# A change to a kernel

A Trainium2 kernel in raw Bass. Each change is traced through the code before it is run; then its result is given, and at the end why.

## The inputs

From the reference program:

~~~python
kernel_name = 'mk_gnn_preln_d4_gnn_r16_0a44e4'
~~~

The reference program's inputs, by name, type and shape:

~~~text
x: float32 [6250, 128]
src: int32 [200000]
dst: int32 [200000]
edge_type_8: int32 [200000]
edge_weight1: float32 [200000, 1]
L0_gnn_W: float32 [128, 256]
L0_gnn_b: float32 [128]
L1_gnn_W1: float32 [128, 128]
L1_gnn_b1: float32 [128]
L1_gnn_W2: float32 [128, 1]
L1_gnn_b2: float32 [1]
L1_gnn_W4: float32 [128, 128]
L1_gnn_b4: float32 [128]
L2_gnn_Wp: float32 [128, 128]
L2_gnn_bp: float32 [128]
L2_gnn_Wl: float32 [128, 128]
L2_gnn_bl: float32 [128]
L2_gnn_Wr: float32 [128, 128]
L3_gnn_weight: float32 [8, 128, 128]
L3_gnn_loop_weight: float32 [128, 128]
~~~

## The kernel

This version passes the check below. Parts that the changes do not touch are left out, as marked.

~~~python
import concourse.bass as bass
from concourse import mybir
from concourse.alu_op_type import AluOpType as ALU
from contextlib import ExitStack
import itertools
ACT = mybir.ActivationFunctionType
AXX = mybir.AxisListType.X
F32, I32, U32, BF16 = mybir.dt.float32, mybir.dt.int32, mybir.dt.uint32, mybir.dt.bfloat16
P = 128
TPG = 4
WIN = 64
CH = 4
NSLOT = 10
HP_SLOT = 7
HP_FIRST = 5
H3_SLOT = 5
NONE = 4
NONE_F = 3
PACK = 2
PACK_SHARE = 1168 / 1563
LATE_OUT, LATE_TURN, LATE_ADD = 4, 5, 3
BUNDLE = 128
SPARE_COLS = 8
OFF_LOAD = 8
PACKS3 = ((4, 36, 2), (2, 76, 2), (1, 148, 2), (1, 244, 3))
SLOTS3, NQ3 = 16, 3
HEAD_END, HEAD_WIN, HEAD_SPAN, HEAD_BATCH = 90, 16, 11, 4
SPAN = 108
MARGIN = 64
H3 = 3 * 128 + 4
MULTIPLY_STEP = 7
H_FIRST, H_VECTOR = 4, 4
KEYS3_TURNS = {3: "keys3_rows", 6: "keys3_spread", 9: "keys3_keys", 13: "keys3_total", 15: "keys3_outside"}
EARLY = 2
NQS = 7
NSR = 7
NQS_TURNED = 3
N_PREP = 25
WEIGHTS_ROUND, EDGES_ROUND = 4, 5
EPS_LN, EPS_NORM = 1e-5, 1e-12
class Sem:
    def __init__(self, handle):
        self.handle, self.value = handle, 0
    def up(self, by=1):
        self.value += by
        return self.value
def gnn_program(nc, ins, out):
# ... lines 48 to 52 left out
    nb = -(-n_nodes // P)
    npad = nb * P
    nt = -(-n_edges // P)
    ng = -(-nt // TPG)
# ... lines 57 to 84 left out
    nth = HEAD_END * TPG
# ... lines 86 to 121 left out
        bundles3.append([k for k in range(k0, min(len(packs3), k0 + SLOTS3 // w)) if packs3[k][2] == w])
# ... lines 123 to 137 left out
    with ExitStack() as ctx:
        def sb(name, shape, dt=F32):
            return ctx.enter_context(nc.sbuf_tensor(name, shape, dt))
        def sem(name):
            return Sem(ctx.enter_context(nc.semaphore(name)))
        def dram(name, shape, dt=F32):
            return nc.dram_tensor(name, shape, dt, kind="Internal").ap()
# ... lines 145 to 149 left out
        parked = [dram("parked_rel", (P, nr * P), U32), dram("parked_wt", (P, nr * P))]
# ... lines 151 to 165 left out
        rows_at = [rows[:, k, :, :] for k in range(NSLOT)]
# ... lines 167 to 176 left out
        third = sb("third", [P, nb * H3 // 2])
        h3 = third[:, :].bitcast(BF16).rearrange("p (b f) -> p b f", f=H3)
        cut = [0]
        for words in (3 * TPG * P, 2 * TPG * P, 2 * P):
            cut.append(cut[-1] + words)
        hp_at = [spare[:, k * hp_words:(k + 1) * hp_words] for k in range(HP_FIRST)]
        hp_at += [third[:, cut[3] + k * hp_words:cut[3] + (k + 1) * hp_words] for k in range(HP_SLOT - HP_FIRST)]
        cut.append(cut[3] + (HP_SLOT - HP_FIRST) * hp_words)
        hT_early = third[:, cut[4]:cut[4] + CH * P]
        stage2_early = third[:, cut[4] + CH * P:cut[4] + 2 * CH * P].rearrange("p (b f) -> p b f", f=P)
        assert cut[4] + 2 * CH * P <= nb * H3 // 2
        rows_hp = [v.rearrange("p (t f) -> p t f", f=2 * P + 1) for v in hp_at]
        dst_bc = third[:, cut[0]:cut[1]].rearrange("p (s e) -> p s e", s=3)
        onehT = third[:, cut[1]:cut[2]].rearrange("p (s e) -> p s e", s=2)
        pwin = third[:, cut[2]:cut[3]].rearrange("p (s f) -> p s f", s=2)
        idx_rel = third[:, 0:rblk].bitcast(U32)
        wt = third[:, rblk:2 * rblk]
# ... lines 194 to 211 left out
        hT = turned_words[:, 0:2 * CH * P].rearrange("p (s e) -> p s e", s=2)
# ... lines 213 to 220 left out
        col_node3 = sb("col_node3", [SLOTS3, len(bundles3)])
        base3_int = sb("base3_int", [1, len(bundles3)], I32)
        n_inside3 = sb("n_inside3", [P, 1])
        outside3 = sb("outside3", [1, 1], I32)
        key = sb("key", [P, npt])
        key3 = key[:, 0:nth]
        rest0 = key[:, 0:2 * CH * P].rearrange("p (s b f) -> p s b f", s=2, f=P)
        wsum = sb("wsum", [BUNDLE, P + 2])
        gsum = sb("gsum", [P, P + 2])
        sum3 = wsum[:, 0:P]
        out3 = gsum[0:SLOTS3, 0:P]
        oneh = sb("oneh", [P, NONE_F, TPG, P])
        oneh_words = oneh[:, :, :, :].rearrange("p s t w -> p (s t w)")
# ... lines 234 to 270 left out
        ps = [ctx.enter_context(nc.psum_tensor(f"ps{i}", [P, 512], F32)) for i in range(8)]
# ... lines 272 to 285 left out
        s_h = sem("s_h")
        s_tr = sem("s_tr")
        s_hT = sem("s_hT")
        s_mm = sem("s_mm")
        s_node = sem("s_node")
        s_relu = sem("s_relu")
        s_tab = [sem(f"s_tab{i}") for i in range(3)]
        s_tabh = sem("s_tabh")
        s_zero = sem("s_zero")
        s_row = [sem(f"s_row{i}") for i in range(max(NSLOT, HP_SLOT))]
# ... lines 296 to 303 left out
        s_diff = sem("s_diff")
# ... lines 305 to 310 left out
        s_pair = sem("s_pair")
# ... lines 312 to 314 left out
        s_pack = sem("s_pack")
        s_wev = sem("s_wev")
        s_turn = sem("s_turn")
        s_wlo = sem("s_wlo")
        s_place = sem("s_place")
        s_off = sem("s_off")
        s_key3 = sem("s_key3")
        s_key3T = sem("s_key3T")
        s_idx3 = sem("s_idx3")
        s_iota3 = sem("s_iota3")
        s_pair3 = sem("s_pair3")
        s_count3 = sem("s_count3")
        s_cev3 = sem("s_cev3")
# ... lines 328 to 344 left out
        s_sub = sem("s_sub")
# ... lines 346 to 351 left out
        gen_sems = [{k: ctx.enter_context(nc.semaphore(f"g{layer}_{k}")) for k in
# ... lines 353 to 380 left out
        tiles = [min(TPG, nt - g * TPG) for g in range(ng)]
# ... lines 382 to 384 left out
        def bcast(v, m):
            return v[:, :].unsqueeze(1).to_broadcast([P, m, P])
        def rows_of(tab, c, m):
            return tab[c * P:(c + m) * P, :].rearrange("(b p) f -> p b f", p=P)
        plan = []
# ... lines 390 to 399 left out
        def take_bank():
            k = turn_at["first"] + turn_at["bank"] % turn_at["of"]
            while k in bank_held:
                assert len(bank_held) < 6
                turn_at["bank"] += 1
                k = turn_at["first"] + turn_at["bank"] % turn_at["of"]
            turn_at["bank"] += 1
            bank_held.add(k)
            return k, bank_free.get(k)
        def give_bank(k, sem, n):
            bank_held.remove(k)
            bank_free[k] = (sem, n)
        def node_up(count=1):
            return s_node.up(count)
        def x_up(c, count=1):
            x_now[c] = s_node.up(count)
            return x_now[c]
        def plan_turn(c, m, slot):
            tr, hT = s_tr.up(), s_hT.up()
            plan.append(("turn", dict(c=c, m=m, slot=slot, h=h_at[c], pst=pst_free.get(slot, 0), tr=tr,
                                      hT_free=hT_free.get(slot, 0), hT=hT)))
            pst_free[slot] = hT
            hT_at[c] = hT
            h_tr[c] = tr
        def plan_self_mm(layer, c, m, slot):
            k, free = take_bank()
            mm = s_mm.up()
            hT_free[slot] = mm
            plan.append(("self_mm", dict(layer=layer, c=c, m=m, slot=slot, hT=hT_at[c], bank=k, free=free, mm=mm)))
            return k, mm
# ... lines 430 to 445 left out
        def plan_split(layer, c, m, ready, slot=None):
# ... lines 447 to 462 left out
        def plan_splits(todo):
            parts = [plan_split(2, c, m, split_ready[c], k % 3) for k, (c, m) in enumerate(todo)]
            for k in range(len(parts) + 2):
                for j in (k, k - 1, k - 2):
                    if 0 <= j < len(parts):
                        next(parts[j])
                yield
# ... lines 470 to 472 left out
        def plan_affine(c, m):
            n_aff[c] = s_aff.up()
            plan.append(("ln_affine", dict(c=c, m=m, nmr=n_nmr[c], x=max(x_now[c], h_read.get(c, 0)), tr=h_tr[c],
                                           pack=h_pack["n"], store=list(h_kept))))
        def plan_stats(layer, i, c, m):
            plan.append(("ln_stats", dict(layer=layer, i=i, c=c, m=m, x=x_now.get(c, 0), stats=s_ln.up(), aggr=s_ln.up(),
                                          std=s_std.up())))
            std = s_std.value
            yield
            plan.append(("ln_scale", dict(c=c, m=m, std=std, recip=s_ln.up(), nmr=s_ln.up())))
            n_nmr[c] = s_ln.value
        def plan_pre(layer, i, c, m, early=False):
# ... lines 485 to 549 left out
        def plan_late_self(layer):
            for i, (c, m) in enumerate(chunks):
                slot = EARLY if layer == 1 else i % 2
                plan_turn(c, m, slot)
                yield
                k, mm = plan_self_mm(layer, c, m, slot)
                yield
                plan_self_add(layer, i, c, m, k, mm)
                yield
# ... lines 559 to 624 left out
        def plan_chunk(layer, i, c, m, added=0, gen=0, early=False):
            yield from plan_post(layer, i, c, m, added, gen)
            if layer < 3:
                yield from plan_pre(layer + 1, i, c, m, early)
        def rounds(chains):
            chains, running = list(chains), []
            while chains or running:
                if chains:
                    running.append(chains.pop(0))
                running = [r for r in running if next(r, "end") != "end"]
                yield
        def interleave(chains):
            for _ in rounds(chains):
                pass
        def plan_edges_in():
            plan.append(("edges_f32", dict(last=s_prep.up(4))))
            n_flt = s_prep.value
            yield
            for v in range(len(edge_maps)):
                for b0 in range(0, nr, CH):
                    k, free = take_bank()
                    turned_at, copied = s_prepT.up(), s_prep.up()
                    plan.append(("edges_turn", dict(v=v, b0=b0, m=min(CH, nr - b0), bank=k, free=free, flt=n_flt,
                                                    turned=turned_at, copied=copied)))
                    give_bank(k, s_prep, copied)
                    yield
# ... lines 651 to 683 left out
        slot_free = {slot: (s_park, s_park.value) for slot in range(H3_SLOT)}
        taken = set()
        n_scat_head = {}
        def plan_heads(rel):
            slot_free.clear()
            n_copy, n_put, tails = {}, {}, []
            plan.append(("heads_begin", dict(tabh=s_tabh.value, node=s_node.value)))
            def scatter(g, one, row):
                e = head_of[g]
                first, last = g == heads[e][0], g == heads[e][-1]
# ... lines 694 to 705 left out
            def finish(k):
                members = head_batches[k]
                n_rel_h[k] = s_hrel.up()
                bank = members[-1] % 3
                plan.append(("rels_h", dict(half=k % 2, n=len(members), bank=bank, copy=n_copy[members[-1]])))
                yield
                for j, e in enumerate(members):
                    plan.append(("add_h", dict(e=e, j=j, bank=bank, rel=n_rel_h[k], add=s_add.value)))
                    s_add.up()
                n_put[members[-1]] = s_add.value
# ... lines 716 to 735 left out
        def plan_edges(layer):
# ... lines 737 to 741 left out
            sums = 2 if layer < 2 else 1
            n_row, n_one, n_scat = {}, {}, {}
            if layer == 3:
                n_scat.update(n_scat_head)
                added_before = s_add.value
            n_bc, n_pw, n_oneT, n_expand, n_hid, n_z, n_gate = ({} for _ in range(7))
            def gather(g):
                if g in n_row:
                    return
                sl = g % slots
                n_row[g] = s_row[sl].up(16 * tiles[g])
                plan.append(("gather", dict(layer=layer, g=g, slot=sl, free=slot_free.get(sl))))
            def onehot(g):
                n_one[g] = s_one.up()
                plan.append(("onehot", dict(layer=layer, g=g, scat=n_scat.get(g - (NONE if layer in (0, 2) else NONE_F), 0),
                                            gate=n_gate.get(g, 0))))
            n_group, n_gturn, n_gadd = {}, {}, {}
            tails, far_tails = [], {}
            def scatter(g):
# ... lines 761 to 763 left out
                first, last = g == g_bundles[v][0], g == g_bundles[v][-1]
                banks = 3 if layer == 3 else 2
                if first:
                    for _ in far_tails.pop(v - banks, ()):
                        pass
                plan.append(("scatter", dict(layer=layer, g=g, v=v, slot=g % slots, sums=sums, one=n_one[g], row=n_row[g],
                                             first=first, last=last, add=n_gadd.get(v - banks, added_before if layer == 3 else 0))))
                if last:
                    far_tails[v] = (finish3 if layer == 3 else finish_far)(v, n_scat[g])
                    tails.append(far_tails[v])
            def finish_far(v, scat):
                st = dict(layer=layer, v=v, sums=sums, scat=scat, lo=s_glo.up(), free=n_gturn.get(v - 1, 0))
                if layer != 1:
                    st["mid"], st["hi"] = s_gev.up(), s_gev.up()
                plan.append(("far_out", st))
                n_gturn[v] = s_gturn.up()
                yield
                plan.append(("far_turn", st))
                yield
                plan.append(("far_add", dict(v=v, sums=sums, turn=n_gturn[v], add=s_add.value)))
                n_gadd[v] = s_add.up()
            def finish3(v, scat):
                yield
                plan.append(("far3_add", dict(v=v, scat=scat, add=s_add.value)))
                n_gadd[v] = s_add.up()
# ... lines 789 to 822 left out
                def compare(i):
                    n_pair[i] = s_pair.up()
                    plan.append(("pair", dict(i=i, w=width_of[i // PACK], count=n_cnt.get(i - nqs, 0), pair=n_pair[i])))
# ... lines 826 to 878 left out
                def load(u):
                    plan.append(("load", dict(u=u, pack=n_pk.get(u - 2, 0), store=list(h_store))))
                    s_cld[u % 2].up(16)
# ... lines 882 to 959 left out
            def fetch_window(g):
                v = g_bundle_of[g]
                first = g == g_bundles[v][0]
                n_bc[g] = s_bc[g % 3].up(16)
                if first:
                    n_pw[v] = s_pw[v % 2].up(16)
                plan.append(("fetch_window", dict(g=g, v=v, first=first, oneT=n_oneT.get(g - 3, 0),
                                                  expand=n_expand.get(g_bundles[v - 2][-1], 0) if v > 1 else 0)))
            def onehot_t(g):
                n_oneT[g] = s_oneT.up()
                plan.append(("onehot_t", dict(g=g, bc=n_bc[g], expand=n_expand.get(g - 2, 0))))
            def expand(g):
                v = g_bundle_of[g]
                n_expand[g] = s_expand.up()
                plan.append(("expand", dict(g=g, v=v, oneT=n_oneT[g], pw=n_pw[v], hid=n_hid.get(g - 2, 0))))
            def hidden(g):
                n_hid[g] = s_hid.up()
                plan.append(("hidden", dict(g=g, slot=g % slots, expand=n_expand[g], row=n_row[g], diff=s_diff.up(),
                                            z=n_z.get(g - 2, 0))))
            def gates(g):
                n_z[g], n_gate[g] = s_z.up(), s_gate.up()
                plan.append(("gates", dict(g=g, hid=n_hid[g], z=n_z[g], gate=n_gate.get(g - 2, 0), one=n_one.get(g - 2, 0))))
            plan.append(("edges_begin", dict(layer=layer, tabh=s_tabh.value, tab=[s.value for s in s_tab], node=s_node.value,
                                             relu=s_relu.value, hT=s_hT.value, mm=s_mm.value, h=s_h.value, sub=s_sub.value,
                                             lo=s_lo.value)))
            if layer == 0:
                for g in range(g0, min(g0 + H3_SLOT, ng)):
                    gather(g)
                s_zero.up(3)
                n_cleared = s_zero.value
# ... lines 990 to 1015 left out
            if layer == 2:
                keys3 = dict(rows=s_key3.up(), spread=s_key3T.up(), total=s_key3T.up(), heads=s_key3.up(4))
                plan.append(("keys3", keys3))
            dense3_left = layer == 3
            for turn in range(turns):
                tails[:] = [tail for tail in tails if next(tail, "end") != "end"]
                for behind, step in steps:
                    if 0 <= turn - behind < ng - g0:
                        step(g0 + turn - behind)
                free = not dense3_left and next(self_steps, "end") == "end"
                for waiting, n_ready in ((by_group, first_bundle + len(n_gadd)), (by_pack, len(n_added))):
                    if free and waiting and len(running) < (0, 1, 2, 2)[layer] and n_ready >= waiting[0][0]:
                        _, i, c, m = waiting.pop(0)
# ... lines 1029 to 1067 left out
            elif layer == 1:
                plan.append(("edges_end", dict(scat=s_scat.value, store=list(h_store), mm=s_mm.value)))
        def plan_general(layer, sums, g0):
            plan.append(("general", dict(layer=layer, sums=sums, g0=g0, add=s_add.value, gen=s_gen.up(),
                                         tab=[s.value for s in s_tab])))
        for layer in range(4):
# ... lines 1074 to 1079 left out
                def relations():
                    for k in range(len(chains) + 1):
                        if k < len(chains):
                            next(chains[k])
                            yield k
                        if k:
                            for _ in chains[k - 1]:
                                yield k
                            yield k
                turn_at["first"], turn_at["of"] = 0, 3
                made = iter(chains)
                def some_h(count):
                    for chain in itertools.islice(made, count):
                        next(chain)
                def step_updates():
                    for chain in updates:
                        next(chain, None)
# ... lines 1097 to 1114 left out
        tables = ((tab_h3[0], idx_src), (tab_hp, idx_src), (tab_h3[1], idx_src), (tab_rel, idx_rel))
# ... lines 1116 to 1120 left out
        def outside_flag(eng, layer):
            flag = outside3 if layer == 3 else outside
            return eng.value_load(flag[0:1, 0:1], min_val=0, max_val=n_edges + (npt + nth) * P)
        def general_vector(e, layer, sums, lo, hi, in_packs):
            q = gen_sems[layer]
            idx = tables[layer][1]
            with e.Fori(lo, hi) as g:
# ... lines 1128 to 1162 left out
                with e.Fori(0, nb) as b:
# ... lines 1164 to 1168 left out
                    if layer in (1, 3):
                        e.tensor_tensor(out=gen_one, in0=gen_one, in1=gen_wt[:, :].unsqueeze(2).to_broadcast([P, TPG, P]),
                                        op=ALU.mult)
                    e.drain().then_inc(q["one"], 1)
                    e.wait_ge(q["scat"], done + 1)
                    a = acc[:, 0:sums, bass.ds(b * P, P)]
# ... lines 1175 to 1177 left out
        def general_gpsimd(e, layer):
            q = gen_sems[layer]
            table = tables[layer][0]
            with e.Fori(0, ng) as g:
                e.wait_ge(q["idx"], g + 1)
                e.sem_inc(q["seen"])
                for t in range(TPG):
                    e.indirect_dma_start(out=gen_to[layer][:, t, 0:table.shape[1]], out_offset=None, in_=table[:, :],
                                         in_offset=bass.IndirectOffsetOnAxis(ap=gen_idx[:, t:t + 1], axis=0)
                                         ).then_inc(q["row"], 16)
                for t in range(TPG if layer == 1 else 0):
                    e.indirect_dma_start(out=gen_pd[:, t, :], out_offset=None, in_=tab_pb[:, :],
                                         in_offset=bass.IndirectOffsetOnAxis(ap=gen_tgt[:, t:t + 1], axis=0)
                                         ).then_inc(q["prow"], 16)
        def general_scalar(e, layer):
            q = gen_sems[layer]
            with e.Fori(0, ng) as g:
                e.wait_ge(q["z"], g + 1)
                e.activation(gate[:, 0, :], zed[:, 0, :], ACT.Sigmoid, bias=b2[:, 0:1]).then_inc(q["gate"], 1)
        def general_tensor(e, layer, sums):
            q = gen_sems[layer]
            at = P if layer == 1 else 0
            with e.Fori(0, ng) as g:
                e.wait_ge(q["row"], (g + 1) * (16 * TPG))
                e.sem_inc(q["seen"])
                with e.Fori(0, nb) as b:
                    e.wait_ge(q["one"], g * nb + b + 1)
                    for t in range(TPG):
                        last = e.matmul(gen_bank[:, 0:P], gen_rows[layer][:, t, at:at + P], gen_one[:, t, :], start=t == 0, stop=t == TPG - 1)
                    for t in range(TPG if sums == 2 else 0):
                        last = e.matmul(gen_bank[:, P:2 * P], ones[:, :], gen_one[:, t, :], start=t == 0, stop=t == TPG - 1)
                    last.then_inc(q["scat"], 1)
        def sync_program(sp):
            sp.wait_ge(s_pad.handle, n_pad)
            for i, (c, m) in enumerate(chunks):
                full = m - 1 if c + m == nb else m
                if full:
                    sp.dma_start(x[:, c:c + full, :], x_in[c * P:(c + full) * P, :].rearrange("(b p) f -> p b f", p=P)
                                 ).then_inc(s_xin[i].handle, 16)
                if c + m == nb:
# ... lines 1218 to 1230 left out
            for kind, st in plan:
# ... lines 1232 to 1235 left out
                elif kind == "park":
                    sp.wait_ge(s_prep.handle, st["turned"])
                    sp.dma_start(parked[0][:, :], turned_rel).then_inc(s_park.handle, 16)
                    sp.dma_start(parked[1][:, :], turned_wt).then_inc(s_park.handle, 16)
                    sp.wait_ge(s_rows.handle, win["rows"])
                    for k in range(off_rows):
# ... lines 1242 to 1250 left out
                elif kind == "load":
                    u = st["u"]
                    if st["pack"]:
                        sp.wait_ge(s_pack.handle, st["pack"])
                    for k in range(2):
                        sp.wait_ge(s_cst[k].handle, st["store"][k])
                    sp.dma_start(counts[:, u % 2, :, :].rearrange("p q w -> p (q w)"), cnt_d[u, :, :]
                                 ).then_inc(s_cld[u % 2].handle, 16)
                elif kind == "keys3":
                    sp.wait_ge(s_park.handle, s_park.value)
                    sp.wait_ge(s_count.handle, s_count.value)
                    sp.dma_start(tmp_words[:, 0:nt3].bitcast(U32), parked[0][:, 0:nt3]).then_inc(s_idx3.handle, 16)
                    sp.dma_start(idx_head, parked[0][:, nt3:nth]).then_inc(s_idxh.handle, 16)
                elif kind == "late":
                    sp.wait_ge(s_pack.handle, st["pack"])
                    sp.wait_ge(s_park.handle, s_park.value)
                    sp.dma_start(idx_rel, parked[0][:, :]).then_inc(s_late.handle, 16)
                    sp.dma_start(wt, parked[1][:, :]).then_inc(s_late.handle, 16)
                    sp.dma_start(wrel.rearrange("p (r o) -> p r o", r=n_rel),
                                 ins["L3_gnn_weight"].rearrange("r i o -> i r o")).then_inc(s_late.handle, 16)
                elif kind == "ln_h" and st["layer"] == 1:
                    c, m = st["c"], st["m"]
                    sp.wait_ge(s_h.handle, st["h"])
                    sp.dma_start(rows_of(tab_hp[:, P:2 * P], c, m), h[:, c:c + m, :]).then_inc(s_tabh.handle, 16)
                elif kind == "ln_h" and st["layer"] == 3:
                    c, m = st["c"], st["m"]
                    sp.wait_ge(s_h.handle, st["h"])
                    sp.dma_start(rows_of(tab_pb, c, m), h[:, c:c + m, :]).then_inc(s_tabh.handle, 16)
                elif kind == "split_lo":
# ... lines 1280 to 1283 left out
                elif kind == "p_out":
                    c, m, slot = st["c"], st["m"], st["slot"]
                    sp.wait_ge(s_relu.handle, st["relu"])
                    sp.dma_start(rows_of(tab_hp[:, 0:P], c, m), stage[:, slot, 0:m, :]).then_inc(s_tab[slot].handle, 16)
                    sp.wait_ge(s_pb.handle, st["pb"])
                    sp.dma_start(rows_of(tab_pb, c, m), stage2[:, slot, 0:m, :]).then_inc(s_tab[slot].handle, 16)
                elif kind == "rel":
                    b, sl = st["b"], st["sl"]
                    rel_rows = tab_rel.rearrange("(n r) f -> n (r f)", r=n_rel)
                    sp.wait_ge(s_relu.handle, st["relu"])
                    sp.wait_ge(s_node.handle, st["node"])
                    sp.dma_start(rel_rows[b * P:(b + 1) * P, :], stage_rel[:, sl, :]).then_inc(s_tab[sl].handle, 16)
                elif kind == "edges_begin" and st["layer"] == 2:
                    sp.wait_ge(s_tabh.handle, st["tabh"])
                    sp.wait_ge(s_hT.handle, st["hT"])
                    sp.wait_ge(s_sub.handle, st["sub"])
                    sp.wait_ge(s_lo.handle, st["lo"])
                elif kind == "edges_begin" and st["layer"] == 1:
                    sp.wait_ge(s_tabh.handle, st["tabh"])
                    for k in range(3):
                        sp.wait_ge(s_tab[k].handle, st["tab"][k])
                    sp.wait_ge(s_node.handle, st["node"])
                    sp.wait_ge(s_relu.handle, st["relu"])
                elif kind == "fetch_window":
                    g, v = st["g"], st["v"]
                    sl, m = g % 3, tiles[g]
                    if st["first"]:
                        if st["expand"]:
                            sp.wait_ge(s_expand.handle, st["expand"])
                        u = len(bundles) + v
                        start = sp.value_load(base_bint[0:1, u:u + 1], min_val=0, max_val=npad - P)
                        sp.dma_start(pwin[:, v % 2, :], tab_pb[bass.ds(start, P), :]).then_inc(s_pw[v % 2].handle, 16)
                    if st["oneT"]:
                        sp.wait_ge(s_oneT.handle, st["oneT"])
# ... lines 1318 to 1329 left out
        def gpsimd_program(pool):
# ... lines 1331 to 1344 left out
            for kind, st in plan:
                if kind == "add_bias0":
                    c, m = st["c"], st["m"]
                    pool.wait_ge(s_h.handle, st["h"])
                    if c == 0:
                        pool.wait_ge(s_wgt.handle, n_wgt)
# ... lines 1351 to 1356 left out
                elif kind == "edges_begin":
                    pool.wait_ge(s_tabh.handle, st["tabh"])
                    for k in range(3):
                        if st["tab"][k]:
                            pool.wait_ge(s_tab[k].handle, st["tab"][k])
                    if st["layer"] == 2:
                        pool.wait_ge(s_lo.handle, st["lo"])
                    elif st["layer"] == 3:
                        pool.wait_ge(s_late.handle, s_late.value)
                elif kind == "gather":
                    g = st["g"]
                    table, idx = tables[st["layer"]]
                    sl = st["slot"]
                    to = (rows_h3, rows_hp, rows_h3, rows_at)[st["layer"]][sl]
                    n = table.shape[1]
                    if st["free"]:
                        pool.wait_ge(st["free"][0].handle, st["free"][1])
                    for t in range(tiles[g]):
                        col = g * TPG + t
                        pool.indirect_dma_start(out=to[:, t, 0:n], out_offset=None, in_=table[:, :],
                                                in_offset=bass.IndirectOffsetOnAxis(ap=idx[:, col:col + 1], axis=0)
                                                ).then_inc(s_row[sl].handle, 16)
                elif kind == "heads_begin":
                    pool.wait_ge(s_tabh.handle, st["tabh"])
                elif kind == "gather_h":
# ... lines 1382 to 1384 left out
                    for t in range(tiles[g]):
                        col = g * TPG + t
                        pool.indirect_dma_start(out=rows_at[sl][:, t, :], out_offset=None, in_=tab_pb[:, :],
                                                in_offset=bass.IndirectOffsetOnAxis(ap=idx_src[:, col:col + 1], axis=0)
                                                ).then_inc(s_row[sl].handle, 16)
                elif kind == "late":
                    pool.wait_ge(s_pack.handle, st["pack"])
                    pool.iota(iota3, [[1, nb * w3]], base=0, channel_multiplier=0,
                              allow_small_or_imprecise_dtypes=True).then_inc(s_iota3.handle, 1)
                elif kind == "p_out":
                    m, slot = st["m"], st["slot"]
                    pool.wait_ge(s_relu.handle, st["relu"])
                    if st["stage"]:
                        pool.wait_ge(s_tab[slot].handle, st["stage"])
                    pool.tensor_tensor(out=stage2[:, slot, 0:m, :], in0=stage[:, slot, 0:m, :], in1=bcast(bias1, m), op=ALU.add
                                       ).then_inc(s_pb.handle, 1)
                elif kind == "post_mm" and st["layer"] == 0:
                    c, m = st["c"], st["m"]
                    pool.wait_ge(s_mm.handle, st["mm"])
                    if st["cnt"]:
                        pool.wait_ge(s_cnt.handle, st["cnt"])
# ... lines 1406 to 1412 left out
        def scalar_program(act):
# ... lines 1414 to 1419 left out
            for kind, st in plan:
                if kind == "weights":
                    act.wait_ge(s_wgt.handle, n_wgt)
                elif kind == "edges_begin" and st["layer"] == 0:
                    act.wait_ge(s_mm.handle, st["mm"])
                    act.wait_ge(s_tabh.handle, st["tabh"])
                    act.wait_ge(s_sub.handle, st["sub"])
                    for k in range(2):
                        act.activation(counts[:, k, :, :], iota_b[:, :].unsqueeze(1).to_broadcast([P, nb, BUNDLE]),
# ... lines 1429 to 1605 left out
        def vector_program(dve):
# ... lines 1607 to 1611 left out
            for kind, st in plan:
# ... lines 1613 to 1850 left out
                elif kind == "pair":
# ... lines 1852 to 1855 left out
                    dve.tensor_scalar(pairs_at[i % NQS][:, 0:nb * w], iota_k[:, 0:nb * w], key[:, i:i + 1], None, ALU.is_equal
                                      ).then_inc(s_pair.handle, 1)
                elif kind == "pack_out":
                    u, width = st["u"], st["width"]
# ... lines 1860 to 1869 left out
                elif kind == "pack_add":
                    u, sums = st["u"], st["sums"]
                    dve.wait_ge(s_turn.handle, st["turn"])
                    if st["add"]:
                        dve.wait_ge(s_add.handle, st["add"])
# ... lines 1875 to 1878 left out
                elif kind == "onehot_t":
# ... lines 1880 to 1882 left out
                    if st["expand"]:
                        dve.wait_ge(s_expand.handle, st["expand"])
                    dve.tensor_scalar(onehT[:, g % 2, 0:m * P], dst_bc[:, g % 3, 0:m * P], win_node[:, g:g + 1], None,
                                      ALU.is_equal).then_inc(s_oneT.handle, 1)
                elif kind == "hidden":
                    g = st["g"]
                    m, sl = tiles[g], g % 2
                    v = ps_t[sl][:, 0:m * P].rearrange("p (t f) -> p t f", f=P)
                    dve.wait_ge(s_expand.handle, st["expand"])
                    dve.wait_ge(s_row[st["slot"]].handle, st["row"])
                    dve.tensor_tensor(out=v, in0=v, in1=rows_hp[st["slot"]][:, 0:m, 0:P], op=ALU.subtract
                                      ).then_inc(s_diff.handle, 1)
                    dve.wait_ge(s_diff.handle, st["diff"])
                    if st["z"]:
                        dve.wait_ge(s_z.handle, st["z"])
                    dve.scalar_tensor_tensor(out=hid[:, sl, 0:m * P].rearrange("p (t f) -> p t f", f=P), in0=v, scalar=0.0,
                                             in1=bcast(w2, m), op0=ALU.max, op1=ALU.mult).then_inc(s_hid.handle, 1)
                elif kind == "general":
# ... lines 1901 to 1903 left out
                    with dve.If(flag):
                        for k in range(3):
                            if st["tab"][k]:
                                dve.wait_ge(s_tab[k].handle, st["tab"][k])
                        if g0:
                            general_vector(dve, layer, sums, 0, g0, True)
# ... lines 1910 to 1923 left out
        def window_rows():
            return (scratch[0:1, row_at[1]:row_at[2]], scratch[0:1, row_at[6]:row_at[7]].bitcast(BF16),
                    scratch[0:1, row_at[3]:row_at[4]].bitcast(I32))
# ... lines 1927 to 1949 left out
            def by_bundle(row, u0, u1, n_p):
                a = bundles[u0][0]
                return row[:, a:a + (u1 - u0) * n_p].rearrange("p (u n) -> p u n", n=n_p)
# ... lines 1953 to 2120 left out
        def rows3():
            return rest3[0:1, 0:nt3], rest3[0:1, nt3:nt3 + n_col3]
        def heads_row():
            at = nt3 + n_col3
            return rest3[0:1, at:at + HEAD_END - ng3], rest3[0:1, at + HEAD_END - ng3:at + HEAD_END - ng3 + n_headrow]
# ... lines 2126 to 2300 left out
        def tensor_program(pe):
            pe.wait_ge(s_const.handle, n_const)
            for kind, st in plan:
# ... lines 2304 to 2449 left out
                elif kind == "scatter_h":
                    g, m, slot = st["g"], tiles[st["g"]], st["slot"]
                    pe.wait_ge(s_one.handle, st["one"])
                    pe.wait_ge(s_row[slot].handle, st["row"])
                    if st["first"]:
                        if st["copy"]:
# ... lines 2456 to 2467 left out
                                         start=r == 0, stop=r == n_rel - 1)
                    last.then_inc(s_hrel.handle, 1)
                elif kind == "scatter":
                    g, v, m, slot = st["g"], st["v"], tiles[st["g"]], st["slot"]
                    pe.wait_ge(s_one.handle, st["one"])
                    pe.wait_ge(s_row[slot].handle, st["row"])
                    if st["first"] and st["add"]:
                        pe.wait_ge(s_add.handle, st["add"])
                    for t in range(m):
                        start, stop = st["first"] and t == 0, st["last"] and t == m - 1
                        if st["layer"] == 3:
                            last = pe.matmul(far3_banks[v % 3][:, 0:P], rows[:, slot, t, :], oneh[:, g % NONE_F, t, :],
                                             start=start, stop=stop)
# ... lines 2481 to 2499 left out
                elif kind == "count":
                    i, w, start, stop = st["i"], st["w"], st["start"], st["stop"]
                    pe.wait_ge(s_pair.handle, st["pair"])
                    for bank, q0, q1, evicted, signals, _ in st["parts"]:
                        if evicted:
# ... lines 2505 to 2509 left out
                elif kind == "pack_mm":
# ... lines 2511 to 2522 left out
                    if q1 == nb:
                        last.then_inc(s_pack.handle, 1)
                elif kind == "pack_turn":
                    u, width = st["u"], st["width"]
# ... lines 2527 to 2549 left out
                        general_tensor(pe, st["layer"], st["sums"])
# ... lines 2551 to 2558 left out
_INS = ["x", "src", "dst", "edge_type_8", "edge_weight1", "L0_gnn_W", "L0_gnn_b", "L1_gnn_W1", "L1_gnn_b1",
        "L1_gnn_W2", "L1_gnn_b2", "L1_gnn_W4", "L1_gnn_b4", "L2_gnn_Wp", "L2_gnn_bp", "L2_gnn_Wl", "L2_gnn_bl",
        "L2_gnn_Wr", "L3_gnn_weight", "L3_gnn_loop_weight"]
def kernel(**inputs):
# ... lines 2563 to 2567 left out
    for name in _INS:
        a = np.ascontiguousarray(inputs[name])
        arrays["in_" + name] = a
        args[name] = nc.dram_tensor("in_" + name, a.shape, mybir.dt.from_np(a.dtype), kind="ExternalInput").ap()
    out = nc.dram_tensor("out_x", args["x"].shape, F32, kind="ExternalOutput").ap()
# ... lines 2573 to 2576 left out
~~~

## The check

Each version is built for the chip and then run in the instruction-level simulator with its race detector on. The run must end, and the outputs must be finite and agree with the reference within bounds. A version can fail by a data race, a semaphore race, a deadlock, NaN or inf, wrong values, a read of memory that it has not written, or a refusal by the build. The simulator fills memory that was never written with NaN and refuses most reads of bytes that still belong to an earlier tile.

## Change 1, to the kernel above

~~~diff
--- before.py
+++ after.py
@@ -22,6 +22,9 @@
 BUNDLE = 128
 SPARE_COLS = 8
 OFF_LOAD = 8
+ROW_FIRST = {1: 20, 3: 18}
+ROW_STEP = {1: 20, 3: 16}
+ROW_LOAD = 8
 PACKS3 = ((4, 36, 2), (2, 76, 2), (1, 148, 2), (1, 244, 3))
 SLOTS3, NQ3 = 16, 3
 HEAD_END, HEAD_WIN, HEAD_SPAN, HEAD_BATCH = 90, 16, 11, 4
@@ -184,7 +187,8 @@
         cut.append(cut[3] + (HP_SLOT - HP_FIRST) * hp_words)
         hT_early = third[:, cut[4]:cut[4] + CH * P]
         stage2_early = third[:, cut[4] + CH * P:cut[4] + 2 * CH * P].rearrange("p (b f) -> p b f", f=P)
-        assert cut[4] + 2 * CH * P <= nb * H3 // 2
+        cut.append(cut[4] + 3 * CH * P)
+        assert cut[5] + 4 * P <= nb * H3 // 2
         rows_hp = [v.rearrange("p (t f) -> p t f", f=2 * P + 1) for v in hp_at]
         dst_bc = third[:, cut[0]:cut[1]].rearrange("p (s e) -> p s e", s=3)
         onehT = third[:, cut[1]:cut[2]].rearrange("p (s e) -> p s e", s=2)
@@ -224,6 +228,10 @@
         outside3 = sb("outside3", [1, 1], I32)
         key = sb("key", [P, npt])
         key3 = key[:, 0:nth]
+        idx_single = {1: key[:, 2 * CH * P:2 * CH * P + P].bitcast(I32), 3: key[:, CH * P + 2 * P:CH * P + 3 * P].bitcast(I32)}
+        single_at = {1: [third[:, cut[5] + k * 2 * P:cut[5] + (k + 1) * 2 * P] for k in range(2)],
+                     3: [key[:, CH * P + k * P:CH * P + (k + 1) * P] for k in range(2)]}
+        assert nth <= CH * P
         rest0 = key[:, 0:2 * CH * P].rearrange("p (s b f) -> p s b f", s=2, f=P)
         wsum = sb("wsum", [BUNDLE, P + 2])
         gsum = sb("gsum", [P, P + 2])
@@ -318,6 +326,9 @@
         s_wlo = sem("s_wlo")
         s_place = sem("s_place")
         s_off = sem("s_off")
+        s_rowidx = sem("s_rowidx")
+        s_moved = {layer: [sem(f"s_moved{layer}{k}") for k in range(2)] for layer in ROW_STEP}
+        s_single = {layer: [sem(f"s_single{layer}{k}") for k in range(2)] for layer in ROW_STEP}
         s_key3 = sem("s_key3")
         s_key3T = sem("s_key3T")
         s_idx3 = sem("s_idx3")
@@ -745,12 +756,28 @@
                 n_scat.update(n_scat_head)
                 added_before = s_add.value
             n_bc, n_pw, n_oneT, n_expand, n_hid, n_z, n_gate = ({} for _ in range(7))
+            singles = list(range(g0 + ROW_FIRST[layer], ng - ROW_LOAD, ROW_STEP[layer])) if layer in ROW_STEP else []
+            single_of = {g: j for j, g in enumerate(singles)}
+            single_full, n_moved = {}, {}
+            def single_rows(g):
+                for j, at in enumerate(singles):
+                    r0 = (g - (at - P // ROW_LOAD - 1)) * ROW_LOAD
+                    if 0 <= r0 < P:
+                        if r0 == 0:
+                            single_full[j] = s_single[layer][j % 2].up(16 * P)
+                        old = singles[j - 2] if j > 1 else None
+                        plan.append(("single_rows", dict(layer=layer, j=j, r0=r0, free=n_moved[old] if old is not None and r0 == 0 else None)))
             def gather(g):
                 if g in n_row:
                     return
                 sl = g % slots
-                n_row[g] = s_row[sl].up(16 * tiles[g])
-                plan.append(("gather", dict(layer=layer, g=g, slot=sl, free=slot_free.get(sl))))
+                n_row[g] = s_row[sl].up(16 * (tiles[g] - (g in single_of)))
+                plan.append(("gather", dict(layer=layer, g=g, slot=sl, free=slot_free.get(sl), n=tiles[g] - (g in single_of))))
+                if g in single_of:
+                    j = single_of[g]
+                    n_moved[g] = s_moved[layer][j % 2], s_moved[layer][j % 2].up(16)
+                    plan.append(("single_copy", dict(layer=layer, j=j, slot=sl, t=tiles[g] - 1, free=slot_free.get(sl),
+                                                     full=single_full[j])))
             def onehot(g):
                 n_one[g] = s_one.up()
                 plan.append(("onehot", dict(layer=layer, g=g, scat=n_scat.get(g - (NONE if layer in (0, 2) else NONE_F), 0),
@@ -767,7 +794,8 @@
                     for _ in far_tails.pop(v - banks, ()):
                         pass
                 plan.append(("scatter", dict(layer=layer, g=g, v=v, slot=g % slots, sums=sums, one=n_one[g], row=n_row[g],
-                                             first=first, last=last, add=n_gadd.get(v - banks, added_before if layer == 3 else 0))))
+                                             first=first, last=last, add=n_gadd.get(v - banks, added_before if layer == 3 else 0),
+                                             moved=n_moved.get(g))))
                 if last:
                     far_tails[v] = (finish3 if layer == 3 else finish_far)(v, n_scat[g])
                     tails.append(far_tails[v])
@@ -974,13 +1002,13 @@
                 plan.append(("expand", dict(g=g, v=v, oneT=n_oneT[g], pw=n_pw[v], hid=n_hid.get(g - 2, 0))))
             def hidden(g):
                 n_hid[g] = s_hid.up()
-                plan.append(("hidden", dict(g=g, slot=g % slots, expand=n_expand[g], row=n_row[g], diff=s_diff.up(),
+                plan.append(("hidden", dict(g=g, slot=g % slots, expand=n_expand[g], row=n_row[g], moved=n_moved.get(g), diff=s_diff.up(),
                                             z=n_z.get(g - 2, 0))))
             def gates(g):
                 n_z[g], n_gate[g] = s_z.up(), s_gate.up()
                 plan.append(("gates", dict(g=g, hid=n_hid[g], z=n_z[g], gate=n_gate.get(g - 2, 0), one=n_one.get(g - 2, 0))))
             plan.append(("edges_begin", dict(layer=layer, tabh=s_tabh.value, tab=[s.value for s in s_tab], node=s_node.value,
-                                             relu=s_relu.value, hT=s_hT.value, mm=s_mm.value, h=s_h.value, sub=s_sub.value,
+                                             relu=s_relu.value, pack=s_pack.value, hT=s_hT.value, mm=s_mm.value, h=s_h.value, sub=s_sub.value,
                                              lo=s_lo.value)))
             if layer == 0:
                 for g in range(g0, min(g0 + H3_SLOT, ng)):
@@ -1019,6 +1047,7 @@
             dense3_left = layer == 3
             for turn in range(turns):
                 tails[:] = [tail for tail in tails if next(tail, "end") != "end"]
+                single_rows(g0 + turn)
                 for behind, step in steps:
                     if 0 <= turn - behind < ng - g0:
                         step(g0 + turn - behind)
@@ -1208,6 +1237,8 @@
                         last = e.matmul(gen_bank[:, P:2 * P], ones[:, :], gen_one[:, t, :], start=t == 0, stop=t == TPG - 1)
                     last.then_inc(q["scat"], 1)
         def sync_program(sp):
+            n_rowidx = {}
+            row_regs = [sp.alloc_register(f"row{k}") for k in range(ROW_LOAD)]
             sp.wait_ge(s_pad.handle, n_pad)
             for i, (c, m) in enumerate(chunks):
                 full = m - 1 if c + m == nb else m
@@ -1264,6 +1295,13 @@
                 elif kind == "late":
                     sp.wait_ge(s_pack.handle, st["pack"])
                     sp.wait_ge(s_park.handle, s_park.value)
+                    a, b = (HEAD_END + ROW_FIRST[3]) * TPG + TPG - 1, ROW_STEP[3] * TPG
+                    n = len(range(HEAD_END + ROW_FIRST[3], ng - ROW_LOAD, ROW_STEP[3]))
+                    with nc.allow_non_contiguous_dma(reason="one index of each partition"):
+                        for k in range(n):
+                            sp.dma_start(idx_single[3][k:k + 1, :].bitcast(U32),
+                                         parked[0][:, a + k * b:a + k * b + 1].rearrange("p o -> o p")).then_inc(s_rowidx.handle, 16)
+                    n_rowidx["of"] += 16 * n
                     sp.dma_start(idx_rel, parked[0][:, :]).then_inc(s_late.handle, 16)
                     sp.dma_start(wt, parked[1][:, :]).then_inc(s_late.handle, 16)
                     sp.dma_start(wrel.rearrange("p (r o) -> p r o", r=n_rel),
@@ -1304,6 +1342,36 @@
                         sp.wait_ge(s_tab[k].handle, st["tab"][k])
                     sp.wait_ge(s_node.handle, st["node"])
                     sp.wait_ge(s_relu.handle, st["relu"])
+                    sp.wait_ge(s_pair.handle, s_pair.value)
+                    sp.wait_ge(s_pack.handle, st["pack"])
+                    a, b = ROW_FIRST[1] * TPG + TPG - 1, ROW_STEP[1] * TPG
+                    n = len(range(ROW_FIRST[1], ng - ROW_LOAD, ROW_STEP[1]))
+                    for k in range(n):
+                        sp.dma_start(idx_single[1][k:k + 1, :], ins["src"][(a + k * b) * P:(a + k * b + 1) * P].rearrange("(o e) -> o e", o=1)
+                                     ).then_inc(s_rowidx.handle, 16)
+                    n_rowidx["of"] = 16 * n
+                    sp.wait_ge(s_rowidx.handle, n_rowidx["of"])
+                elif kind == "edges_begin" and st["layer"] == 3:
+                    for k in range(3):
+                        if st["tab"][k]:
+                            sp.wait_ge(s_tab[k].handle, st["tab"][k])
+                    sp.wait_ge(s_rowidx.handle, n_rowidx["of"])
+                elif kind == "single_rows":
+                    layer, j, r0 = st["layer"], st["j"], st["r0"]
+                    table, stage_to = tables[layer][0], single_at[layer][j % 2]
+                    if st["free"]:
+                        sp.wait_ge(st["free"][0].handle, st["free"][1])
+                    sp.load(row_regs, idx_single[layer][j:j + 1, r0:r0 + ROW_LOAD])
+                    for r in range(ROW_LOAD):
+                        row = sp.snap(row_regs[r], min_val=0, max_val=table.shape[0] - 1)
+                        sp.dma_start(stage_to[r0 + r:r0 + r + 1, :], table[bass.ds(row, 1), :]).then_inc(s_single[layer][j % 2].handle, 16)
+                elif kind == "single_copy":
+                    layer, j, sl = st["layer"], st["j"], st["slot"]
+                    to = (rows_hp if layer == 1 else rows_at)[sl]
+                    sp.wait_ge(s_single[layer][j % 2].handle, st["full"])
+                    if st["free"]:
+                        sp.wait_ge(st["free"][0].handle, st["free"][1])
+                    sp.dma_start(to[:, st["t"], 0:tables[layer][0].shape[1]], single_at[layer][j % 2]).then_inc(s_moved[layer][j % 2].handle, 16)
                 elif kind == "fetch_window":
                     g, v = st["g"], st["v"]
                     sl, m = g % 3, tiles[g]
@@ -1371,7 +1439,7 @@
                     n = table.shape[1]
                     if st["free"]:
                         pool.wait_ge(st["free"][0].handle, st["free"][1])
-                    for t in range(tiles[g]):
+                    for t in range(st["n"]):
                         col = g * TPG + t
                         pool.indirect_dma_start(out=to[:, t, 0:n], out_offset=None, in_=table[:, :],
                                                 in_offset=bass.IndirectOffsetOnAxis(ap=idx[:, col:col + 1], axis=0)
@@ -1890,6 +1958,8 @@
                     v = ps_t[sl][:, 0:m * P].rearrange("p (t f) -> p t f", f=P)
                     dve.wait_ge(s_expand.handle, st["expand"])
                     dve.wait_ge(s_row[st["slot"]].handle, st["row"])
+                    if st["moved"]:
+                        dve.wait_ge(st["moved"][0].handle, st["moved"][1])
                     dve.tensor_tensor(out=v, in0=v, in1=rows_hp[st["slot"]][:, 0:m, 0:P], op=ALU.subtract
                                       ).then_inc(s_diff.handle, 1)
                     dve.wait_ge(s_diff.handle, st["diff"])
@@ -2471,6 +2541,8 @@
                     g, v, m, slot = st["g"], st["v"], tiles[st["g"]], st["slot"]
                     pe.wait_ge(s_one.handle, st["one"])
                     pe.wait_ge(s_row[slot].handle, st["row"])
+                    if st["moved"]:
+                        pe.wait_ge(st["moved"][0].handle, st["moved"][1])
                     if st["first"] and st["add"]:
                         pe.wait_ge(s_add.handle, st["add"])
                     for t in range(m):
~~~

### Trace

**Step 1. Hunks.**
- Constants `ROW_FIRST`, `ROW_STEP`, `ROW_LOAD = 8`.
- `cut[5] = cut[4] + 3 * CH * P`, with a new bound on `third`.
- `idx_single` and `single_at`: views of `key` and `third`.
- Nine semaphores: `s_rowidx`, four `s_moved`, four `s_single`.
- Plan: `singles`, `single_rows`, a shorter `gather`, `single_copy`; `moved` in `scatter` and `hidden`; `pack` in `edges_begin`; `single_rows(g0 + turn)` in the turn loop.
- SP: eight registers, index loads in `late` and layer 1's `edges_begin`, a layer 3 `edges_begin`, and the two new kinds.
- Pool: `range(st["n"])`. DVE and PE: a wait on `moved`.

**Step 2. Sizes.** The cuts are 1536, 2560, 2816. With `rows_hp` at 257 words by four tiles, a slot is 1028 words, so `cut[4]` = 4872, `cut[5]` = 4872 + 1536 = 6408, and staging ends at 6920. The bound is `nb * 194`, which needs nb of 36 or more. `key` is `[P, npt]`; `idx_single[1]` ends at column 1152. `PACK_SHARE = 1168 / 1563` suggests nt = 1563 and npt near 1168, so it fits on that reading, with ng = 391. `nth` = 360, at most 512. No SBUF tensor is added. The total of semaphores cannot be formed from the printed lines.

**Step 3. The singles, by hand.** Layer 1, taking g0 = 0 and ng = 391: 20, 40, ..., 380, which is 19. For at = 20, `r0 = (g - 3) * 8`: g = 3 gives 0, g = 18 gives 120, g = 19 gives 128 and stops. Sixteen loads of eight rows make 128. The first trip is not before turn 0. For at = 380 the turns are 363 to 378. Layer 3 with g0 = 90: 108, 124, ..., 380, which is 18; at = 108 starts at g = 91, turn 1. The step of 16 makes the next single start at at − 1, after the last load at at − 2.

Is `single_full[j]` defined before `gather(at)`? It is set at r0 = 0, seventeen turns earlier. The `steps` table is left out, but a gather at turn `at` or a little earlier finds it. Is `n_moved[old]` defined? Layer 3's j = 2 is at 140 and starts at turn-group 123; old = 108 was gathered around 108. Layer 1 has more room.

**Step 4. Do the index columns match the groups?** Layer 1: a = 20·4 + 3 = 83, b = 80, so k names tile t = 3 of group 20 + 20k. `single_copy` uses `t=tiles[g] - 1` = 3, and Pool gathers t = 0..2. Layer 3: a = 108·4 + 3 = 435, b = 64, matching groups 108 + 16k when g0 is `HEAD_END`. The line giving g0 is left out. The partial last tile is kept away by `ng - ROW_LOAD`. Layer 3 takes its column from the same `parked[0]` that is copied to `idx_rel`, the table's index tensor.

**Step 5. Does writing indices into `key` race with its readers?** The printed reader is `key[:, i:i + 1]` in `pair`. SP waits `sp.wait_ge(s_pair.handle, s_pair.value)` in layer 1's begin. That value is the final one, since the plan is finished by then; could pairs still be planned after layer 1's begin and deadlock SP? In layer 2, `keys3` waits for the final `s_count`, and a count waits for its pair; `key3` also overlays `key`. Counts are stored and reloaded by `load`. So pairs end before layer 2's loop, and layer 1 works on far groups with gates; the lines of the pack plan are partly left out. `key3` takes columns 0 to 359, disjoint from layer 3's 512 to 895 and from 1024 onward. `rest0` also overlays columns 0 to 1023; its users are left out, but its two slots do not match the three slots of `plan_splits` for layer 2, and `key` itself must follow it.

**Step 6. Does staging in `third` overwrite a live h3?** Layer 0's h3 is read by the pack matmuls. SP waits `st["pack"]`, which is `s_pack.value` at layer 1's `edges_begin`, and the increment is on the last matmul. That closes the read side. Later splits rewrite h3 for layer 2. The last reader of staging is `single_copy`; PE waits `moved` before that group's scatter, and `edges_end` carries `scat=s_scat.value`. The rows in `cut[3]`..`cut[4]` of the same tensor depend on the same order. The early views end at cut[4] + 1024 = 5896, under 6408.

**Step 7. DMA completion on the staging.** One single gets 128 DMAs of 16 increments, 2048. The DMA page of the Trainium skill says that only the full count proves landing, and that two in-flight uses sharing a semaphore can fill each other's count. Can j + 2 add to `s_single[layer][j % 2]` before j's wait? At r0 = 0 of j + 2, SP waits `n_moved[old]`; SP has already passed j's `full` wait in program order. j + 1 has the other parity. So the count 2048·(j//2 + 1) is exact. The top is 10·2048 = 20480 in layer 1. The DMA page of the Trainium skill does not say what a semaphore's maximum is.

For `s_moved`, each parity has one copy in flight: copy j + 2 follows SP's wait on copy j. Staging reuse is guarded by the same wait.

**Step 8. The destination slot.** `single_copy` takes `slot_free.get(sl)`, the same pair as `gather`, and waits it on SP. Group 20 in layer 1 uses slot 20 % 7 = 6, already used by group 13, so the entry exists. Pool and SP write different t. `hidden` reads `rows_hp[...][:, 0:m, 0:P]` after both the row and `moved` waits. The scatter waits both too. Row counts drop by 16 on both sides: `up(16 * (tiles[g] - 1))` and three gathers. Widths: `single_at[1]` is 256 words against tab_hp's 2P; `single_at[3]` is 128 against `rows_at`'s P.

**Step 9. Tables and index loads.** Layer 1's begin already waits `s_tabh` and all `s_tab`; layer 3's new branch waits `s_tab`, which the `rel` stores increment. `s_rowidx`: 19·16 = 304 is waited at layer 1; `late` adds 18·16 = 288, and 592 is waited at layer 3's begin before any load. `n_rowidx["of"] +=` is reached after layer 1's assignment, since `late` refers to a layer 3 preparation.

**Step 10. Can SP block itself?** Each new wait names an increment planned earlier: full, slot free, moved. SP runs in plan order, so a `fetch_window` behind a `single_copy` is not needed by the scatter that frees that older slot; that scatter was planned already, with its windows. No cycle appears.

**Step 11. Legality.** The strided parked column goes under `allow_non_contiguous_dma`; 128 four-byte runs are far below 65,535 descriptors. Destinations are one partition each. Eight registers are loaded from contiguous int32 and made into values through `snap`, as rewritten registers require. Nothing printed shows the register limit.

**Step 12. Weighing.** No printed line leads to a failure. The riskiest access is the staging write into `third` while h3 might be read; `sp.wait_ge(s_pack.handle, st["pack"])` closes it. What remains is left-out users of `key` and `third`, and build limits on registers or semaphores. The forecast is a pass.

Verdict before the run: it passes the check (chance of passing: 77 in 100).

### Result

The version passed the check.

## Why change 1 passed

A near version was refused by the build:

~~~text
ValueError: Your last dimension for parked_rel ap.ap=[[1664, 128]] isn't contiguous! This results in O(n) DMAs for 1 element each. Fix or silence with `dma_start(..., allow_slow_non_contiguous=True)` or `with nc.allow_non_contiguous_dma(reason=...)`, which add [1, 1] padding
  line 2637, in kernel: gnn_program(nc, args, out)
  line 2618, in gnn_program: block.sync(sync_program)
  line 1352, in sync_program: sp.dma_start(idx_single[k:k + 1, :].bitcast(U32), parked[0][:, a + k * b:a + k * b + 1].rearrange("p o -> o p")
~~~

From that version to this one (the hunks that bear on the fault; 11 others are left out):

~~~diff
--- before.py
+++ after.py
@@ -1294,4 +1296,11 @@
                     sp.wait_ge(s_pack.handle, st["pack"])
                     sp.wait_ge(s_park.handle, s_park.value)
+                    a, b = (HEAD_END + ROW_FIRST[3]) * TPG + TPG - 1, ROW_STEP[3] * TPG
+                    n = len(range(HEAD_END + ROW_FIRST[3], ng - ROW_LOAD, ROW_STEP[3]))
+                    with nc.allow_non_contiguous_dma(reason="one index of each partition"):
+                        for k in range(n):
+                            sp.dma_start(idx_single[3][k:k + 1, :].bitcast(U32),
+                                         parked[0][:, a + k * b:a + k * b + 1].rearrange("p o -> o p")).then_inc(s_rowidx.handle, 16)
+                    n_rowidx["of"] += 16 * n
                     sp.dma_start(idx_rel, parked[0][:, :]).then_inc(s_late.handle, 16)
                     sp.dma_start(wt, parked[1][:, :]).then_inc(s_late.handle, 16)
@@ -1347,10 +1356,5 @@
                         if st["tab"][k]:
                             sp.wait_ge(s_tab[k].handle, st["tab"][k])
-                    a, b = (HEAD_END + ROW_FIRST[3]) * TPG + TPG - 1, ROW_STEP[3] * TPG
-                    n = len(range(HEAD_END + ROW_FIRST[3], ng - ROW_LOAD, ROW_STEP[3]))
-                    for k in range(n):
-                        sp.dma_start(idx_single[k:k + 1, :].bitcast(U32), parked[0][:, a + k * b:a + k * b + 1].rearrange("p o -> o p")
-                                     ).then_inc(s_rowidx.handle, 16)
-                    sp.wait_ge(s_rowidx.handle, n_rowidx["of"] + 16 * n)
+                    sp.wait_ge(s_rowidx.handle, n_rowidx["of"])
                 elif kind == "single_rows":
                     layer, j, r0 = st["layer"], st["j"], st["r0"]
~~~

The place most likely to break is the load of layer 3's single indices. Each is a column of `parked[0]`, one 4-byte word per partition, turned by `.rearrange("p o -> o p")`. The near version issued that load bare under layer 3's `edges_begin`, and the build refused it: `ap.ap=[[1664, 128]]` "isn't contiguous", 128 words at a step of 1664. The deciding rule comes from the message: such a DMA must be fixed or silenced, by an argument of `dma_start` or by the context manager that it names. This version has the line `with nc.allow_non_contiguous_dma(reason="one index of each partition")` around the loop in `late`, and of the index load layer 3's begin keeps only the wait, `sp.wait_ge(s_rowidx.handle, n_rowidx["of"])`, after its waits on `s_tab`. Layer 1 reads a contiguous slice of `ins["src"]` and needs no silencing.

The silenced form stays sound: the DMA page of the Trainium skill says a strided last dim costs one descriptor per element, so 128 per load and, with the 18 loads that ng = 391 gives, 18·128 = 2304 in all, and no engine comes near 65,535.

The rest holds by waits: SP waits `full` before the copy, the copy waits the slot's `free`, and DVE and PE wait `moved` as well as the row count. The near version's other differences were not run, since its build stopped first.

On a chip. No chip run of this version is shown, and a pass in the simulator leaves that open.

The trace in hindsight. Step 11 decided it: it named `allow_non_contiguous_dma` around the parked column, the very line whose lack stopped the near version. The recounts agree: 19 and 18 singles and 304 + 288 = 592 on `s_rowidx`, all with the inferred ng = 391, and 6920 columns needing nb of 36.

Steps 2, 3, 4, 5, 9 and 10 rest partly on left-out lines: the value of npt, the line giving g0, the `steps` table, the users of `rest0`, the plan order of `late`, and the window order. The pass settles for the checker that `third` and `key` are large enough, that registers and semaphores suffice, that `src` loads with its dtype, and that no race or deadlock appeared in the run.

To carry over. When a change to a raw Bass kernel adds a DMA that reads one column of a row-major DRAM tensor, check whether its last dimension is strided: the builder refuses it unless it is silenced, and then count one descriptor per element.
